# Cross-attention, then a dense and top-2 routed mixture-of-experts feed-forward

A Trainium2 kernel in raw Bass, and a series of changes to it. Each change is traced through the code, then its result is given.

The kernel works on 32 blocks of 128 tokens, taken as 8 groups of 4; `bodies` runs a prologue, one body per group and a tail on each engine but SP, overlapping attention for one group with projection, normalisation and routing for its neighbours. Small matmul results pass one at a time through `ps_stage`, counted by `stage_filled` and `stage_copied`, while scores, exponentials and attention outputs use `ps_score`, `ps_st` and `ps_att`. Pool scatters each token's payload into the DRAM table `rows`, two DMAs per block, counted by `scattered`. Afterwards a dense feed-forward and then NT routed tiles run as a pipeline of `layer1`, `relu` (split between the scalar and vector engines) and `layer2`, ordered by `hid_filled`, `relu_s`, `relu_v`, `y_filled` and `y_ready`. Pool writes each routed tile into `expert_out`, counted by `y_sent`, and the SP queue moves rows in and results out.

## The inputs

The reference program's inputs, by name, type and shape:

~~~text
x: float32 [32, 128, 128]
ctx_768: float32 [32, 128, 96]
L0_xattn_Wq: float32 [128, 128]
L0_xattn_bq: float32 [128]
L0_xattn_Wk: float32 [96, 128]
L0_xattn_bk: float32 [128]
L0_xattn_Wv: float32 [96, 128]
L0_xattn_bv: float32 [128]
L0_xattn_Wo: float32 [128, 128]
L0_xattn_bo: float32 [128]
L0_ffn_Wr: float32 [128, 2]
L0_ffn_br: float32 [2]
L0_ffn_Wg: float32 [128, 8]
L0_ffn_bg: float32 [8]
L0_ffn_W1: float32 [8, 128, 512]
L0_ffn_b1: float32 [8, 512]
L0_ffn_W2: float32 [8, 512, 128]
L0_ffn_b2: float32 [8, 128]
L0_ffn_D1: float32 [128, 512]
L0_ffn_d1b: float32 [512]
L0_ffn_D2: float32 [512, 128]
L0_ffn_d2b: float32 [128]
~~~

## The kernel

This version passes the check below. Parts that the changes do not touch are left out, as marked.

~~~python
from contextlib import ExitStack
import concourse.bass as bass
from concourse import mybir
ALU = mybir.AluOpType
ACT = mybir.ActivationFunctionType
AX = mybir.AxisListType
F32 = mybir.dt.float32
F32R = mybir.dt.float32r
F16 = mybir.dt.float16
I32 = mybir.dt.int32
U32 = mybir.dt.uint32
P = 128
CLAMP = 10000.0
EPS = 1e-5
TINY_EXPONENT = 87.0
TINY = 1.6458115e-38
WSCALE = 16.0
def cross_attention_moe(nc, x, ctx_in, wq, bq, wk, bk, wv, bv, wo, bo, wr, br, wg, bg,
                        w1, b1, w2, b2, d1, d1b, d2, d2b, out):
    NB, _, C = x.shape
    CK = ctx_in.shape[2]
    H = 16
    D = C // H
    E = wg.shape[1]
    FF = w1.shape[2]
    FC = FF // P
    TOP = 2
    T = NB * P
    G = 4
    NG = NB // G
    GT = G * P
    HG = H // 4
    RD = E + 2
    ROW = C + 2 * E
    CAP = T + P
    NT = TOP * T // P + E
# ... lines 37 to 39 left out
    rows = nc.dram_tensor("routed_rows", (E * CAP + P, ROW), F32, kind="Internal").ap()
    expert_out = nc.dram_tensor("expert_out", (TOP * T, C), F32, kind="Internal").ap()
# ... lines 42 to 49 left out
    with ExitStack() as stack:
        def sb(name, shape, dt=F32):
            return stack.enter_context(nc.sbuf_tensor(name, shape, dt))
        def sem(name):
            return stack.enter_context(nc.semaphore(name))
# ... lines 55 to 145 left out
        y_at = sb("y_at", [P, 4], I32)
        y_back = v_sb[:, 0, :, :, :].rearrange("p s h d -> p (s h d)").rearrange("p (a s c) -> p a s c", a=2, s=G)
        ps_score = stack.enter_context(nc.psum_tensor("ps_score", [P, 2, 512], F32))
        ps_st = stack.enter_context(nc.psum_tensor("ps_st", [P, 2, 2, 512], F32))
        ps_stage = stack.enter_context(nc.psum_tensor("ps_stage", [P, 512], F32))
        ps_att = stack.enter_context(nc.psum_tensor("ps_att", [P, 512], F32))
        y_bank = (ps_stage, ps_att)
        def hid_bank(j, c):
            half_c, at = c // (FC // 2), c % (FC // 2)
            return ps_st[:, half_c, j % 2, at * P:(at + 1) * P]
        small_loaded = sem("small_loaded")
        x0_loaded = sem("x0_loaded")
        x_loaded = sem("x_loaded")
        ctx_loaded = [sem(f"ctx_loaded{i}") for i in range(2)]
        w1_loaded = [sem(f"w1_loaded{i}") for i in range(2)]
        ffn_loaded = sem("ffn_loaded")
# ... lines 162 to 210 left out
        PRE = ["ctxT", "xT", "q", "k", "v", "qr0", "qr1", "qr2", "qr3", "kr0", "kr1", "kr2", "kr3"]
        POST = ["attT", "wo", "tokT", "logits", "rank", "mixT", "bias"]
        GAPS = [
# ... lines 214 to 218 left out
        FULL = [name for slot in GAPS for gap in sorted(slot) for name in slot[gap]]
        NPRE, NPOST, NFULL = len(PRE), len(POST), len(FULL)
        SMALL = 14
        POOL_CONSTS, S_CONSTS, V_CONSTS = 27, 3, 13
        IDENT_AT = 8
        ROUTE, ROUTE_DIF, ROUTE_CHOSEN, ROUTE_MIX = 25, 10, 12, 20
        SENT = 16 * TOP * G
        FREE = 2
        def bodies(eng, prologue, body, tail):
            def no(base, names, turn=0):
                return {name: NFULL * turn + base + i for i, name in enumerate(names)}
            prologue(no(0, PRE))
            body(0, 0, -1, no(NPRE, PRE), True, False)
            with eng.Fori(0, (NG - 2) // 2) as i:
                for u in range(2):
                    body(2 * i + 1 + u, (1 + u) % 2, i, no(2 * NPRE + NFULL * u, FULL, 2 * i), True, True)
            body(NG - 1, 1, (NG - 2) // 2, no(2 * NPRE + NFULL * (NG - 2), POST), False, True)
            tail(NG - 1, 1, (NG - 1) // 2, no(2 * NPRE + NFULL * (NG - 2) + NPOST, POST))
        def in_gap(s, which, no):
            return [name for name in GAPS[s].get(which, []) if name in no]
        def hold(eng, s, value):
            eng.wait_ge(s, value)
            eng.nop(nofuse=True)
        block = stack.enter_context(nc.Block())
        @block.sync
        def _(sp):
            sp.dma_start(xs[:, 0:G, :], x_v[:, 0:G, :]).then_inc(x0_loaded, 16)
            sp.dma_start(ctx_sb[:, 0, :, :], ctx_v[:, 0:G, :]).then_inc(ctx_loaded[0], 16)
            def row(v, n=P):
                return v.rearrange("(a n) -> a n", a=1).to_broadcast([n, v.shape[0]])
# ... lines 249 to 257 left out
            sp.dma_start(ctx_sb[:, 1, :, :], ctx_v[:, G:2 * G, :]).then_inc(ctx_loaded[1], 16)
            sp.dma_start(xs[:, G:NB, :], x_v[:, G:NB, :]).then_inc(x_loaded, 16)
            sp.dma_start(w2_sb[:, 0:E * FC * C].rearrange("p (e c d) -> p e c d", e=E, c=FC), w2_v)\
              .then_inc(ffn_loaded, 16)
            sp.dma_start(w2_sb[:, E * FC * C:].rearrange("p (c d) -> p c d", c=FC), d2_v).then_inc(ffn_loaded, 16)
            with nc.allow_non_contiguous_dma(reason="hidden biases become columns"):
                sp.dma_start(b1_sb[:, 0:E * FC].rearrange("p (e c) -> p e c", e=E), b1_v).then_inc(ffn_loaded, 16)
                sp.dma_start(b1_sb[:, E * FC:], d1b_v).then_inc(ffn_loaded, 16)
            for e in range(E + 1):
                if e >= 2:
                    sp.wait_ge(w1_split, 3 * (e - 1))
                sp.dma_start(w1_raw[:, e % 2, :], w1_v[:, e, :] if e < E else d1).then_inc(w1_loaded[e % 2], 16)
            def load_ctx(g, par, copied):
                sp.wait_ge(stage_copied, copied)
                sp.dma_start(ctx_sb[:, par, :, :], ctx_v[:, bass.ds(G * g, G), :]).then_inc(ctx_loaded[par], 16)
            load_ctx(2, 0, 1)
            load_ctx(3, 1, NPRE + 1)
            with sp.Fori(0, (NG - 4) // 2) as i:
                for u in range(2):
                    load_ctx(2 * i + 4 + u, u, 2 * NFULL * i + 2 * NPRE + NFULL * u + 1)
            sp.wait_ge(table, 1)
            for e in range(E):
                r = sp.value_load(tab_pad[0:1, e:e + 1], min_val=0, max_val=E * CAP - P)
                sp.dma_start(rows[bass.ds(r, P), :], pad_rows[:, :]).then_inc(pads_written, 16)
            sp.wait_ge(pads_written, 16 * E)
            for j in range(4):
                sp.wait_ge(y_sent[j], 16)
            for par in range(2):
                sp.wait_ge(scattered[par], SENT * NG // 2 + 16)
            sp.wait_ge(table, 2)
            def load_rows(k, j, used):
                r = sp.value_load(tab_row[0:1, bass.ds(k, 1)], min_val=0, max_val=E * CAP)
                if used is not None:
                    sp.wait_ge(y_ready, used)
                sp.dma_start(row_sb[:, j, :], rows[bass.ds(r, P), :]).then_inc(row_loaded[j], 16)
            for j in range(4):
                load_rows(j, j, None)
            with sp.Fori(1, NT // 4) as it:
                for j in range(4):
                    load_rows(4 * it + j, j, 4 * it + (j - 3 + NB + FREE))
            for j in range(4):
                sp.wait_ge(y_sent[j], 16 * NT // 4 + 16)
            back_v = expert_out.rearrange("(b p t) c -> p b (t c)", p=P, t=TOP)
            def store(g):
                sp.wait_ge(sum2, g + 1)
                sp.dma_start(out_v[:, G * g:G * g + G, :], xs[:, G * g:G * g + G, :]).then_inc(stored, 16)
            for g in range(NG):
                if g >= 2:
# ... lines 306 to 309 left out
            store(NG - 1)
            sp.wait_ge(stored, 16 * NG)
        @block.gpsimd
        def _(pool):
            n = 0
            def made(ins):
                nonlocal n
                n += 1
                ins.then_inc(consts, 1)
            made(pool.memset(ident[:, :], 0.0))
            made(pool.memset(half[:, :], -0.5))
# ... lines 321 to 324 left out
            made(pool.memset(before[:, :], 1.0))
            pool.wait_ge(consts, n)
            made(pool.affine_select(out=ident[:, :], in_=ident[:, :], compare_op=ALU.not_equal, fill=1.0,
                                    base=0, pattern=[[-1, P]], channel_multiplier=1))
            assert n == IDENT_AT
            def rstd(which, g):
                hold(pool, ln_aggr[which], G * g + G)
                pool.tensor_scalar(ln_eps[:, which, :], ln_mv[:, which, :, 1], EPS, None, ALU.add)\
                    .then_inc(ln_inv[which], 1)
                pool.wait_ge(ln_inv[which], 2 * g + 1)
                pool.tensor_tensor(ln_rstd[:, which, :], ln_eps[:, which, :], half[:, :], ALU.pow)\
                    .then_inc(ln_inv[which], 1)
            rstd(0, 0)
            for r in range(3):
# ... lines 339 to 341 left out
            for r in range(0, P, 32):
                for low in range(2):
                    pool.wait_ge(consts, n)
                    made(pool.affine_select(out=pick_raw[:, :, :], in_=pick_raw[:, :, :], compare_op=ALU.not_equal,
                                            fill=1.0, base=-(r + HG * low), pattern=[[-1, HG], [0, P]],
# ... lines 347 to 361 left out
            assert n == POOL_CONSTS, n
            def add_bo(g):
                pool.wait_ge(xn_ready, G * g + G)
                pool.tensor_tensor(xs[:, bass.ds(G * g, G), :], xs[:, bass.ds(G * g, G), :],
                                   ob_row[:, :].unsqueeze(1).to_broadcast([P, G, C]), ALU.add).then_inc(xbo_ready, 1)
            def scatter(g, par):
                hold(pool, route, ROUTE * g + ROUTE)
                for s in range(G):
                    for t in range(TOP):
                        pool.indirect_dma_start(
                            rows, bass.IndirectOffsetOnAxis(ap=slot_at[:, par, s, t:t + 1], axis=0),
                            pay[:, par, s, :], None, bounds_check=E * CAP + P - 1, oob_is_err=False)\
                            .then_inc(scattered[par], 16)
            def split_w1():
                for e in range(E + 1):
                    pool.wait_ge(w1_loaded[e % 2], 16 * (e // 2 + 1))
                    raw, high = w1_raw[:, e % 2, :], w1_part[:, 0, e * FF:(e + 1) * FF]
                    pool.tensor_scalar(raw, raw, WSCALE, None, ALU.mult).then_inc(w1_split, 1)
                    pool.wait_ge(w1_split, 3 * e + 1)
                    pool.tensor_copy(high, raw).then_inc(w1_split, 1)
                    pool.wait_ge(w1_split, 3 * e + 2)
                    pool.tensor_tensor(w1_part[:, 1, e * FF:(e + 1) * FF], raw, high, ALU.subtract)\
                        .then_inc(w1_split, 1)
            pool.wait_ge(consts, POOL_CONSTS)
            piece = P // 8
            for i, s in enumerate(scattered + y_sent):
                at = slice(piece * i, piece * (i + 1) if i < 5 else P)
                pool.dma_start(rows[E * CAP + at.start:E * CAP + at.stop, :], pad_rows[at, :]).then_inc(s, 16)
            def prologue(no):
                pool.wait_ge(small_loaded, 16 * SMALL)
                add_bo(0)
            def body(g, par, half_g, no, pre, post):
                if pre:
                    rstd(0, g + 1)
                if post:
                    rstd(1, g - 1)
                if pre:
                    add_bo(g + 1)
                if post:
                    scatter(g - 1, 1 - par)
                else:
                    split_w1()
            def tail(g, par, half_g, no):
                rstd(1, g)
                scatter(g, par)
            bodies(pool, prologue, body, tail)
            with pool.Fori(0, NT // 4) as it:
                for j in range(4):
                    hold(pool, y_ready, 4 * it + (j + 1 + NB + FREE))
                    pool.indirect_dma_start(
                        expert_out, bass.IndirectOffsetOnAxis(ap=y_at[:, j:j + 1], axis=0), y_sb[:, j, :], None,
                        bounds_check=TOP * T - 1, oob_is_err=False).then_inc(y_sent[j], 16)
        def tiles(eng, n, step):
            with eng.Fori(0, n // 4 - 1) as it:
                for j in range(4):
                    step(4 * it + j, j, it, 2)
            for j in range(4):
                step(n - 4 + j, j, n // 4 - 1, 3 - j)
        @block.scalar
        def _(act):
            act.wait_ge(consts, IDENT_AT)
            act.copy(ident16[:, :], ident[:, :]).then_inc(consts_s, 1)
            act.wait_ge(small_loaded, 16 * SMALL)
# ... lines 425 to 427 left out
            def stage(name, g, no, par):
# ... lines 429 to 431 left out
                if name in ("q", "k"):
                    part, col, s = (q_part, qb_col, q_high) if name == "q" else (k_part, kb_col, k_high)
                    act.activation(part[:, 0, :], ps_stage[:, :], ACT.Identity, bias=col[:, :]).then_inc(s, 1)
                    return
                if name == "tokT":
                    dst = tokT[:, :, bass.ds(g * GT, GT)].rearrange("p h (s t) -> p s h t", s=G)
                    src = ps_stage[:, :].bitcast(F16).rearrange("p (s h t) -> p s h t", s=G, h=2)
                else:
# ... lines 440 to 443 left out
                        "kr": lambda: (k_rows[:, par, int(name[2]), :], ps_stage[:, :]),
                        "attT": lambda: (attT[:, :], ps_stage[:, :]),
                        "mixT": lambda: (mixT[:, :], ps_stage[0:E + 1, :]),
                    }[name.rstrip("0123")]()
                act.copy(dst, src).then_inc(stage_copied, 1)
            def token_high(g, par, sent):
                act.wait_ge(scattered[par], sent + 16)
                act.wait_ge(tok_ready, G * g + G)
                act.copy(pay[:, par, :, 0:C // 2].bitcast(F16), tok[:, :, :]).then_inc(tok_high, 1)
            def router_exp(g):
                act.wait_ge(route, ROUTE * g + ROUTE_DIF)
                act.activation(dif_exp[:, :, :, :], dif[:, :, :, :], ACT.Exp).then_inc(dif_exped, 1)
            def shift_copy(b, p):
                act.wait_ge(shift_turned, b + 1)
                act.copy(shiftT[:, p, :], ps_att[:, 0:P]).then_inc(shift_copied, 1)
            def prologue(no):
                for name in PRE:
                    stage(name, 0, no, 0)
                shift_copy(0, 0)
            def body(g, par, half_g, no, pre, post):
                for s in range(G):
                    b = G * g + s
                    def gap(which):
                        for name in in_gap(s, which, no):
                            stage(name, g + 1 if name in PRE else g - 1, no, 1 - par)
                    def exp(unit):
                        act.wait_ge(st_filled, 2 * b + unit + 1)
                        if post or s > 0:
                            act.wait_ge(pv_done, 2 * b + unit - 1)
                        act.activation(probs[:, unit, :, :].rearrange("p h t -> p (h t)"),
                                       ps_st[:, unit, :, :].rearrange("p j t -> p (j t)"), ACT.Exp)\
                            .then_inc(exp_done, 1)
# ... lines 476 to 485 left out
                    act.wait_ge(pv_done, 2 * b + 2)
                    act.copy(oT[:, :], ps_att[:, :]).then_inc(o_copied, 1)
                    gap("e")
                    gap("f")
                    if pre or s < G - 1:
                        shift_copy(b + 1, (s + 1) % 2)
            def tail(g, par, half_g, no):
                for name in POST:
                    stage(name, g, no, par)
                    if name == "wo":
                        token_high(g, par, SENT * half_g)
                    if name == "logits":
                        router_exp(g)
            bodies(act, prologue, body, tail)
            def relu(k, j, bias):
                act.wait_ge(hid_filled, k + 1)
                act.wait_ge(y_filled, k + 1)
                for c in range(FC // 2):
                    act.activation(hid[:, j % 2, c, :], hid_bank(j, c), ACT.Relu,
                                   bias=bias(c)).then_inc(relu_s, 1)
            def dense(k, j, it, more):
                if more > 0:
                    relu(k + 1, j + 1, dense_bias)
            def dense_bias(c):
                return b1_sb[:, E * FC + c:E * FC + c + 1]
# ... lines 511 to 515 left out
            def tile_copy(k, j):
                act.wait_ge(tile_filled, k + 1)
                act.wait_ge(hid_filled, NB + k - 1)
                act.copy(tileT[:, j % 2, :], ps_score[:, j % 2, 0:P].bitcast(F16)).then_inc(tile_copied, 1)
            def expert_relu(k, j):
                e = act.value_load(tab_e[0:1, bass.ds(k, 1)], min_val=0, max_val=E - 1)
                relu(NB + k, j, lambda c: b1_sb[:, bass.ds(e * FC + c, 1)])
            def expert(k, j, it, more):
                if more > 1:
                    tile_copy(k + 2, j)
                if more > 0:
                    expert_relu(k + 1, j + 1)
# ... lines 528 to 533 left out
        def _(pe):
            pe.wait_ge(consts, POOL_CONSTS)
            pe.wait_ge(consts_s, S_CONSTS)
            pe.wait_ge(consts_v, V_CONSTS)
            def score(b, unit, s, par):
                t = slice(s * P, (s + 1) * P)
                for m in range(HG):
                    for jj in range(2):
                        q4 = slice(64 * unit + 32 * jj, 64 * unit + 32 * jj + 32)
                        mm = pe.matmul(ps_score[:, jj, m * P:(m + 1) * P], q_rows[q4, par, m, t],
                                       k_rows[q4, par, m, t], start=True, stop=True, tile_position=(q4.start, 0))
                mm.then_inc(score_filled, 1)
            def scoreT(b, unit, s, par):
                t = slice(s * P, (s + 1) * P)
                for m in range(HG):
                    for jj in range(2):
                        q4 = slice(64 * unit + 32 * jj, 64 * unit + 32 * jj + 32)
                        to = ps_st[:, unit, jj, m * P:(m + 1) * P]
                        pe.matmul(to, k_rows[q4, par, m, t], q_rows[q4, par, m, t], start=True, stop=False,
                                  tile_position=(q4.start, 0))
                        mm = pe.matmul(to, pick[q4, m, :], shiftT[q4, s % 2, :], start=False, stop=True,
                                       tile_position=(q4.start, 0))
                mm.then_inc(st_filled, 1)
            def values(b, unit, s, par):
                pe.wait_ge(clamp_done, 2 * b + unit + 1)
                for m in range(HG):
                    for jj in range(2):
                        j = 2 * unit + jj
                        mm = pe.matmul(ps_att[32 * j:32 * j + 32, m * P:(m + 1) * P],
                                       v_sb[:, par, s, 4 * m + j, :], probs[:, unit, HG * jj + m, :],
                                       start=True, stop=True, tile_position=(0, 32 * j))
                mm.then_inc(pv_done, 1)
            def shift_turn(b, p):
                pe.wait_ge(shift_steps, 3 * b + 3)
                pe.transpose(ps_att[:, 0:P], shift_part[:, p, :, :].rearrange("p j r -> p (j r)").bitcast(F32),
                             ident[:, :]).then_inc(shift_turned, 1)
# ... lines 570 to 631 left out
            def prologue(no):
                for name in PRE:
                    stage(name, 0, no, 0, 16)
                pe.wait_ge(stage_copied, no["kr3"] + 1)
                score(0, 0, 0, 0)
                pe.wait_ge(max_done, 1)
                score(0, 1, 0, 0)
                shift_turn(0, 0)
            def body(g, par, half_g, no, pre, post):
                for s in range(G):
                    b = G * g + s
                    more = pre or s < G - 1
                    s1, par1 = (s + 1, par) if s < G - 1 else (0, 1 - par)
                    def gap(which):
                        for name in in_gap(s, which, no):
                            stage(name, g + 1 if name in PRE else g - 1, no, 1 - par, 16 * (half_g + 2))
                    def unit_free(unit):
                        if post or s > 0:
                            pe.wait_ge(exp_done, 2 * b + unit - 1)
# ... lines 651 to 657 left out
                    if more:
                        if s == G - 1:
                            pe.wait_ge(stage_copied, no["kr3"] + 1)
                        pe.wait_ge(max_done, 2 * b + 2)
                        score(b + 1, 0, s1, par1)
# ... lines 663 to 671 left out
                    for m in range(HG):
                        mm = pe.transpose(ps_att[:, m * P:(m + 1) * P], oT[:, m * P:(m + 1) * P], ident[:, :])
                    mm.then_inc(o_turned, 1)
                    gap("f")
                    if more:
                        pe.wait_ge(att_ready, b + 1)
                        shift_turn(b + 1, (s + 1) % 2)
            def tail(g, par, half_g, no):
                for name in POST:
                    stage(name, g, no, par, None)
            bodies(pe, prologue, body, tail)
            def layer1(k, j, e, x_high, x_low):
                pe.wait_ge(relu_s, 2 * k + 2)
                pe.wait_ge(relu_v, 2 * k + 2)
                for c in range(FC):
                    for i, (w, xp) in enumerate(((0, x_high), (0, x_low), (1, x_high))):
                        mm = pe.matmul(hid_bank(j, c), w1_part[:, w, bass.ds(e * FF + c * P, P)],
                                       xp, start=(i == 0), stop=(i == 2))
                mm.then_inc(hid_filled, 1)
            def layer2(k, j, e):
                pe.wait_ge(y_ready, k + 1)
                for i, c in enumerate((0, FC // 2, 1, FC // 2 + 1)):
                    pe.wait_ge(relu_s if c < FC // 2 else relu_v, 2 * k + c % (FC // 2) + 1 + FREE * FC // 2)
                    mm = pe.matmul(y_bank[j % 2][:, 0:C], hid[:, j % 2, c, :], w2_sb[:, bass.ds((e * FC + c) * C, C)],
                                   start=(i == 0), stop=(i == FC - 1))
                mm.then_inc(y_filled, 1)
            def dense_layer1(b, j):
                layer1(b, j, E, tokT[:, 0, bass.ds(b * P, P)], tokT[:, 1, bass.ds(b * P, P)])
            def dense(k, j, it, more):
                if more > 0:
                    dense_layer1(k + 1, j + 1)
                layer2(k, j, E)
            pe.wait_ge(w1_split, 3 * (E + 1))
            pe.wait_ge(ffn_loaded, 16 * 4)
            pe.wait_ge(exp_done, 2 * NB)
            pe.sem_inc(y_filled, FREE)
            dense_layer1(0, 0)
            pe.wait_ge(stage_copied, 2 * NPRE + NFULL * (NG - 2) + 2 * NPOST)
            pe.wait_ge(att_ready, NB)
            tiles(pe, NB, dense)
            def turn(k, j, it):
                pe.wait_ge(row_loaded[j % 4], 16 * it + 16)
                pe.wait_ge(tile_copied, k + 1)
                for h in range(2):
                    mm = pe.transpose(ps_score[:, j % 2, 0:P].bitcast(F16)[:, h * P:(h + 1) * P],
                                      row_sb[:, j % 4, h * C // 2:(h + 1) * C // 2].bitcast(F16), ident16[:, :])
                mm.then_inc(tile_filled, 1)
            def expert_layer1(k, j):
                e = pe.value_load(tab_e[0:1, bass.ds(k, 1)], min_val=0, max_val=E - 1)
                pe.wait_ge(tile_copied, k + 1 + FREE)
                layer1(NB + k, j, e, tileT[:, j % 2, 0:P], tileT[:, j % 2, P:2 * P])
            def expert(k, j, it, more):
                if more > 1:
                    turn(k + 2, j + 2, it + (j + 2) // 4)
                if more > 0:
                    expert_layer1(k + 1, j + 1)
                e = pe.value_load(tab_e[0:1, bass.ds(k, 1)], min_val=0, max_val=E - 1)
                layer2(NB + k, j, e)
            pe.wait_ge(table, 2)
            pe.wait_ge(max_done, 2 * NB)
            turn(0, 0, 0)
            turn(1, 1, 0)
            expert_layer1(0, 0)
            tiles(pe, NT, expert)
        @block.vector
        def _(dve):
            def ln(which, g):
                for s in range(G):
                    dve.bn_stats(ln_raw[:, which, s, :], xs[:, bass.ds(G * g + s, 1), :].rearrange("p a c -> p (a c)"))\
                       .then_inc(ln_stats[which], 1)
                hold(dve, ln_stats[which], G * g + G)
                for s in range(G):
                    dve.bn_aggr(ln_mv[:, which, s, :], ln_raw[:, which, s, :]).then_inc(ln_aggr[which], 1)
            def norm(which, g, to, done):
                dve.wait_ge(ln_inv[which], 2 * g + 2)
                for s in range(G):
                    dve.tensor_scalar(to[:, s, :], xs[:, bass.ds(G * g + s, 1), :].rearrange("p a c -> p (a c)"),
                                      ln_mv[:, which, s, 0:1], ln_rstd[:, which, s:s + 1],
                                      ALU.subtract, ALU.mult).then_inc(done, 1)
# ... lines 751 to 753 left out
            def made(ins):
                nonlocal n
                n += 1
                ins.then_inc(consts_v, 1)
# ... lines 758 to 762 left out
            dve.wait_ge(small_loaded, 16 * SMALL)
            dve.tensor_scalar(wr_sb[:, :], wr_sb[:, :], WSCALE, None, ALU.mult).then_inc(consts_v, 1)
            n += 1
            dve.wait_ge(consts_v, n)
# ... lines 767 to 769 left out
            made(dve.tensor_scalar(b2_sb[0:E, :], b2_sb[0:E, :], WSCALE, None, ALU.mult))
            dve.wait_ge(consts, POOL_CONSTS)
            made(dve.tensor_tensor(sel[:, 0, :], sel_raw[:, 0, :], sel_raw[:, 1, :], ALU.add))
            made(dve.tensor_copy(sel[:, 1, :], sel_raw[:, 2, :]))
# ... lines 774 to 778 left out
            def take_max(b, unit, p):
                dve.wait_ge(score_filled, 2 * b + unit + 1)
                dve.tensor_reduce(score_max[:, p, 2 * unit:2 * unit + 2, :],
                                  ps_score[:, :, :].rearrange("p j (m t) -> p j m t", m=HG), AX.X, ALU.max)\
                   .then_inc(max_done, 1)
            def shifts(b, p):
                dve.wait_ge(max_done, 2 * b + 2)
                dve.tensor_scalar(shift[:, p, :, :], score_max[:, p, :, :], CLAMP, floor_max, ALU.min, ALU.max)\
                   .then_inc(shift_steps, 1)
                dve.wait_ge(shift_steps, 3 * b + 1)
                dve.tensor_scalar(shift_part[:, p, :, 0:HG], shift[:, p, :, :], -1.0, None, ALU.mult)\
                   .then_inc(shift_steps, 1)
                dve.wait_ge(shift_steps, 3 * b + 2)
                dve.scalar_tensor_tensor(out=shift_part[:, p, :, HG:2 * HG], in0=shift[:, p, :, :], scalar=-1.0,
                                         in1=shift_part[:, p, :, 0:HG].bitcast(F32),
                                         op0=ALU.mult, op1=ALU.subtract).then_inc(shift_steps, 1)
            def clamp(b, unit):
                dve.wait_ge(exp_done, 2 * b + unit + 1)
                dve.tensor_scalar(probs[:, unit, :, :], probs[:, unit, :, :], 1.0, TINY, ALU.min, ALU.max)\
                   .then_inc(clamp_done, 1)
            def normalise(b, par, s):
                dve.wait_ge(o_turned, b + 1)
                turned = ps_att[:, :].rearrange("p (h r) -> p h r", r=32)
                dve.reciprocal(sums_inv[:, :], turned[:, :, D]).then_inc(sums_ready, 1)
                dve.wait_ge(sums_ready, b + 1)
                dve.tensor_tensor(att[:, par, s, :].rearrange("p (h d) -> p h d", d=D), turned[:, :, 0:D],
                                  sums_inv[:, :].unsqueeze(2).to_broadcast([P, H, D]), ALU.mult)\
                   .then_inc(att_ready, 1)
            def low(name, g, no):
                part, col, s = (q_part, qb_col, q_high) if name == "q" else (k_part, kb_col, k_high)
                dve.wait_ge(s, g + 1)
                dve.scalar_tensor_tensor(out=part[:, 1, :], in0=ps_stage[:, :], scalar=col[:, :],
                                         in1=part[:, 0, :].bitcast(F32), op0=ALU.add, op1=ALU.subtract)\
                   .then_inc(stage_copied, 1)
            def v_copy(no, par):
                dve.wait_ge(stage_filled, no["v"] + 1)
                dve.tensor_tensor(v_sb[:, par, :, :, 0:D], ps_stage[:, :].rearrange("p (s h d) -> p s h d", s=G, d=D),
                                  vb_row[:, :].rearrange("p (h d) -> p h d", d=D).unsqueeze(1)
                                  .to_broadcast([P, G, H, D]), ALU.add).then_inc(stage_copied, 1)
            def residual(name, g, no):
                dve.wait_ge(stage_filled, no[name] + 1)
                if name == "wo":
                    dve.wait_ge(xbo_ready, g + 1)
                xg = xs[:, bass.ds(G * g, G), :]
                dve.tensor_tensor(xg, ps_stage[:, :].rearrange("p (s c) -> p s c", s=G), xg, ALU.add)\
                   .then_inc(stage_copied, 1)
            def token_low(g, par):
                dve.wait_ge(tok_high, g + 1)
                dve.tensor_tensor(pay[:, par, :, C // 2:C].bitcast(F16), tok[:, :, :],
                                  pay[:, par, :, 0:C // 2].bitcast(F16), ALU.subtract).then_inc(tok_low, 1)
            class Route:
                def __init__(self, g, at):
                    self.g, self.at = g, at
                def did(self, ins):
                    ins.then_inc(route, 1)
                    self.at += 1
                def wait(self, at):
                    dve.wait_ge(route, ROUTE * self.g + at)
            def each_mask(v):
                return v.unsqueeze(3).to_broadcast([P, G, TOP, E])
            def choose(g, no):
                r = Route(g, 0)
                dve.wait_ge(stage_filled, no["logits"] + 1)
                dve.scalar_tensor_tensor(
                    out=lg[:, :, 8:8 + RD], in0=ps_stage[:, 0:16 * G].rearrange("p (s n) -> p s n", n=16)[:, :, 0:RD],
                    scalar=1.0 / WSCALE, in1=rb_row[:, :].unsqueeze(1).to_broadcast([P, G, RD]),
                    op0=ALU.mult, op1=ALU.add).then_inc(stage_copied, 1)
                hold(dve, stage_copied, no["logits"] + 1)
                for s in range(G):
                    r.did(dve.max(lg[:, s, 0:8], lg[:, s, 10:10 + E]))
                hold(dve, route, ROUTE * g + G)
                for s in range(G):
                    r.did(dve.max_index(top_at[:, s, :], lg[:, s, 0:8], lg[:, s, 10:10 + E]))
                pairs = lg[:, :, 0:16].rearrange("p s (a r) -> p s a r", a=2)
                r.did(dve.tensor_tensor(dif[:, :, :, 0], pairs[:, :, :, 1], pairs[:, :, :, 0], ALU.subtract))
                r.did(dve.tensor_tensor(dif[:, :, :, 1], pairs[:, :, :, 0], pairs[:, :, :, 1], ALU.subtract))
                assert r.at == ROUTE_DIF
                r.wait(8)
                for_e = expert_no[:, :].unsqueeze(1).unsqueeze(1).to_broadcast([P, G, TOP, E])
                r.did(dve.tensor_tensor(mask[:, :, :, :], each_mask(top_at[:, :, 0:TOP]), for_e, ALU.is_equal))
                r.wait(11)
                r.did(dve.tensor_tensor(chosen[:, :, :], mask[:, :, 0, :], mask[:, :, 1, :], ALU.add))
                assert r.at == ROUTE_CHOSEN
            def weigh(g, par):
                r = Route(g, ROUTE_CHOSEN)
                dve.wait_ge(dif_exped, g + 1)
                r.did(dve.tensor_scalar(dif_sum[:, :, :, :], dif_exp[:, :, :, :], 1.0, None, ALU.add))
                r.wait(13)
                r.did(dve.reciprocal(share[:, :, :, :], dif_sum[:, :, :, :]))
                r.wait(14)
                r.did(dve.scalar_tensor_tensor(out=wsh[:, :, :], in0=share[:, :, 0, :], scalar=1.0 / WSCALE,
                                               in1=share[:, :, 1, 0:1].to_broadcast([P, G, TOP]),
                                               op0=ALU.mult, op1=ALU.mult))
                r.did(dve.tensor_scalar(dense_w[:, bass.ds(G * g, G)], share[:, :, 1, 1], 1.0 / WSCALE, None, ALU.mult))
                r.did(dve.tensor_copy(mixw[:, :, E], share[:, :, 1, 1]))
                r.wait(15)
                r.did(dve.tensor_tensor(wmask[:, :, :, :], mask[:, :, :, :], each_mask(wsh[:, :, :]), ALU.mult))
                r.wait(18)
                r.did(dve.tensor_tensor(pay[:, par, :, C:C + E], wmask[:, :, 0, :], wmask[:, :, 1, :], ALU.add))
                r.did(dve.tensor_tensor(mixw[:, :, 0:E], wmask[:, :, 0, :], wmask[:, :, 1, :], ALU.add))
# ... lines 879 to 881 left out
            def place(g, par, no):
                r = Route(g, 21)
                dve.wait_ge(stage_filled, no["rank"] + 1)
                r.did(dve.tensor_tensor(pos[:, :, :], ps_stage[:, 0:E * G].rearrange("p (s e) -> p s e", s=G),
                                        count[:, :].unsqueeze(1).to_broadcast([P, G, E]), ALU.add))
                r.wait(22)
                r.did(dve.tensor_scalar(target0[:, :], target0[:, :], float(TOP * GT), None, ALU.add))
                dve.tensor_tensor(count[:, :], ps_stage[:, E * G:E * G + E], count[:, :], ALU.add)\
                   .then_inc(stage_copied, 1)
                r.did(dve.tensor_tensor(mpos[:, :, :, :], mask[:, :, :, :],
                                        pos[:, :, :].unsqueeze(2).to_broadcast([P, G, TOP, E]), ALU.mult))
                r.wait(24)
                with nc.allow_low_precision(reason="row numbers are exact in float32"):
                    r.did(dve.tensor_reduce(slot_at[:, par, :, :], mpos[:, :, :, :], AX.X, ALU.add))
                assert r.at == ROUTE
            def prologue(no):
                low("q", 0, no)
                low("k", 0, no)
                v_copy(no, 0)
                dve.wait_ge(x_loaded, 16)
                take_max(0, 0, 0)
                take_max(0, 1, 0)
                shifts(0, 0)
# ... lines 905 to 941 left out
            def tail(g, par, half_g, no):
                residual("wo", g, no)
                dve.wait_ge(stage_copied, no["wo"] + 1)
                ln(1, g)
                norm(1, g, tok, tok_ready)
                token_low(g, par)
                choose(g, no)
                weigh(g, par)
                place(g, par, no)
                residual("bias", g, no)
            bodies(dve, prologue, body, tail)
            dve.wait_ge(ffn_loaded, 16 * 4)
            dve.tensor_scalar(b1_sb[:, :], b1_sb[:, :], WSCALE, None, ALU.mult).then_inc(consts_v, 1)
            dve.wait_ge(consts_v, V_CONSTS + 1)
            dve.wait_ge(stage_copied, 2 * NPRE + NFULL * (NG - 2) + 2 * NPOST)
            dve.tensor_copy(tab_pad[:, :], count[0:1, :]).then_inc(table, 1)
            steps = 0
            def did(ins):
                nonlocal steps
                steps += 1
                ins.then_inc(tab_steps, 1)
                dve.wait_ge(tab_steps, steps)
            NE = NT + 4
# ... lines 965 to 983 left out
            did(dve.tensor_scalar(tab_e[:, :], tile_e[:, :], float(E - 1), None, ALU.min))
            dve.memset(shift[:, 0, 0, 0:1], 0.0).then_inc(table, 1)
            def relu(k, j, bias):
                dve.wait_ge(hid_filled, k + 1)
                dve.wait_ge(y_filled, k + 1)
                for c in range(FC // 2, FC):
                    dve.tensor_scalar(hid[:, j % 2, c, :], hid_bank(j, c), bias(c), 0.0,
                                      ALU.add, ALU.max).then_inc(relu_v, 1)
            def dense_bias(c):
                return b1_sb[:, E * FC + c:E * FC + c + 1]
            def dense(k, j, it, more):
                if more > 0:
                    relu(k + 1, j + 1, dense_bias)
                dve.wait_ge(y_filled, k + 1 + FREE)
                xb = xs[:, bass.ds(k, 1), :].rearrange("p a c -> p (a c)")
                dve.scalar_tensor_tensor(out=xb, in0=y_bank[j % 2][:, 0:C], scalar=dense_w[:, bass.ds(k, 1)],
                                         in1=xb, op0=ALU.mult, op1=ALU.add).then_inc(y_ready, 1)
            dve.sem_inc(relu_v, FREE * FC // 2)
            dve.sem_inc(y_ready, FREE)
            relu(0, 0, dense_bias)
            tiles(dve, NB, dense)
            def expert(k, j, it, more):
                if more > 0:
                    e1 = dve.value_load(tab_e[0:1, bass.ds(k + 1, 1)], min_val=0, max_val=E - 1)
                    relu(NB + k + 1, j + 1, lambda c: b1_sb[:, bass.ds(e1 * FC + c, 1)])
                e = dve.value_load(tab_e[0:1, bass.ds(k, 1)], min_val=0, max_val=E - 1)
                dve.wait_ge(y_sent[j], 16 * it + 16)
                dve.tensor_copy(y_at[:, j:j + 1], row_sb[:, j, bass.ds(e + (C + E), 1)].bitcast(I32)).then_inc(y_target, 1)
                dve.wait_ge(y_filled, NB + k + 1 + FREE)
                dve.tensor_scalar(y_sb[:, j, :], y_bank[j % 2][:, 0:C], row_sb[:, j, bass.ds(e + C, 1)], None,
                                  ALU.mult).then_inc(y_ready, 1)
            e0 = dve.value_load(tab_e[0:1, 0:1], min_val=0, max_val=E - 1)
            relu(NB, 0, lambda c: b1_sb[:, bass.ds(e0 * FC + c, 1)])
            tiles(dve, NT, expert)
            for g in range(NG):
                dve.wait_ge(back_loaded[g % 2], 16 * (g // 2 + 1))
# ... lines 1020 to 1023 left out
_INS = ['x', 'ctx_768', 'L0_xattn_Wq', 'L0_xattn_bq', 'L0_xattn_Wk', 'L0_xattn_bk', 'L0_xattn_Wv', 'L0_xattn_bv',
        'L0_xattn_Wo', 'L0_xattn_bo', 'L0_ffn_Wr', 'L0_ffn_br', 'L0_ffn_Wg', 'L0_ffn_bg', 'L0_ffn_W1', 'L0_ffn_b1',
        'L0_ffn_W2', 'L0_ffn_b2', 'L0_ffn_D1', 'L0_ffn_d1b', 'L0_ffn_D2', 'L0_ffn_d2b']
_OUTS = [((32, 128, 128), 'float32')]
def kernel(**inputs):
# ... lines 1029 to 1034 left out
    for name in _INS:
        a = _np.ascontiguousarray(inputs[name])
        arrays[f"in_{name}_dram"] = a
        args.append(nc.dram_tensor(f"in_{name}_dram", a.shape, _mybir.dt.from_np(a.dtype), kind="ExternalInput").ap())
    for i, (shape, dtype) in enumerate(_OUTS):
        dt = _mybir.dt.from_np(_np.dtype(dtype))
        args.append(nc.dram_tensor(f"out_{i}_dram", shape, dt, kind="ExternalOutput").ap())
# ... lines 1042 to 1046 left out
~~~

## The check

Each version is built for the chip and then run in the instruction-level simulator with its race detector on. The run must end, and the outputs must be finite and agree with the reference within bounds. A version can fail by a data race (a PSUM bank conflict among them), a semaphore race, a deadlock, NaN or inf, wrong values, a read of memory that it has not written, or a refusal by the build. The simulator fills memory that was never written with NaN and refuses most reads of bytes that still belong to an earlier tile.

## Change 1, to the kernel above

~~~diff
--- before.py
+++ after.py
@@ -279,11 +279,10 @@
             for e in range(E):
                 r = sp.value_load(tab_pad[0:1, e:e + 1], min_val=0, max_val=E * CAP - P)
                 sp.dma_start(rows[bass.ds(r, P), :], pad_rows[:, :]).then_inc(pads_written, 16)
-            sp.wait_ge(pads_written, 16 * E)
-            for j in range(4):
-                sp.wait_ge(y_sent[j], 16)
+            sp.dma_start(rows[E * CAP:E * CAP + P, :], pad_rows[:, :]).then_inc(pads_written, 16)
+            sp.wait_ge(pads_written, 16 * (E + 1))
             for par in range(2):
-                sp.wait_ge(scattered[par], SENT * NG // 2 + 16)
+                sp.wait_ge(scattered[par], SENT * NG // 2)
             sp.wait_ge(table, 2)
             def load_rows(k, j, used):
                 r = sp.value_load(tab_row[0:1, bass.ds(k, 1)], min_val=0, max_val=E * CAP)
@@ -296,7 +295,7 @@
                 for j in range(4):
                     load_rows(4 * it + j, j, 4 * it + (j - 3 + NB + FREE))
             for j in range(4):
-                sp.wait_ge(y_sent[j], 16 * NT // 4 + 16)
+                sp.wait_ge(y_sent[j], 16 * NT // 4)
             back_v = expert_out.rearrange("(b p t) c -> p b (t c)", p=P, t=TOP)
             def store(g):
                 sp.wait_ge(sum2, g + 1)
@@ -382,11 +381,6 @@
                     pool.wait_ge(w1_split, 3 * e + 2)
                     pool.tensor_tensor(w1_part[:, 1, e * FF:(e + 1) * FF], raw, high, ALU.subtract)\
                         .then_inc(w1_split, 1)
-            pool.wait_ge(consts, POOL_CONSTS)
-            piece = P // 8
-            for i, s in enumerate(scattered + y_sent):
-                at = slice(piece * i, piece * (i + 1) if i < 5 else P)
-                pool.dma_start(rows[E * CAP + at.start:E * CAP + at.stop, :], pad_rows[at, :]).then_inc(s, 16)
             def prologue(no):
                 pool.wait_ge(small_loaded, 16 * SMALL)
                 add_bo(0)
@@ -447,7 +441,7 @@
                     }[name.rstrip("0123")]()
                 act.copy(dst, src).then_inc(stage_copied, 1)
             def token_high(g, par, sent):
-                act.wait_ge(scattered[par], sent + 16)
+                act.wait_ge(scattered[par], sent)
                 act.wait_ge(tok_ready, G * g + G)
                 act.copy(pay[:, par, :, 0:C // 2].bitcast(F16), tok[:, :, :]).then_inc(tok_high, 1)
             def router_exp(g):
@@ -501,7 +495,7 @@
                 act.wait_ge(hid_filled, k + 1)
                 act.wait_ge(y_filled, k + 1)
                 for c in range(FC // 2):
-                    act.activation(hid[:, j % 2, c, :], hid_bank(j, c), ACT.Relu,
+                    act.activation(hid[:, j % 2, c, :], ps_st[:, 0, j % 2, c * P:(c + 1) * P], ACT.Relu,
                                    bias=bias(c)).then_inc(relu_s, 1)
             def dense(k, j, it, more):
                 if more > 0:
@@ -1007,7 +1001,7 @@
                     e1 = dve.value_load(tab_e[0:1, bass.ds(k + 1, 1)], min_val=0, max_val=E - 1)
                     relu(NB + k + 1, j + 1, lambda c: b1_sb[:, bass.ds(e1 * FC + c, 1)])
                 e = dve.value_load(tab_e[0:1, bass.ds(k, 1)], min_val=0, max_val=E - 1)
-                dve.wait_ge(y_sent[j], 16 * it + 16)
+                dve.wait_ge(y_sent[j], 16 * it)
                 dve.tensor_copy(y_at[:, j:j + 1], row_sb[:, j, bass.ds(e + (C + E), 1)].bitcast(I32)).then_inc(y_target, 1)
                 dve.wait_ge(y_filled, NB + k + 1 + FREE)
                 dve.tensor_scalar(y_sb[:, j, :], y_bank[j % 2][:, 0:C], row_sb[:, j, bass.ds(e + C, 1)], None,
~~~

The six Pool DMAs that fill the last block of `rows` give way to one SP DMA counted on `pads_written`, the `scattered` and `y_sent` thresholds lose their 16, and the scalar `relu` spells out its `ps_st` slice. Two things are to be checked: whether `pad_rows` is complete when the SP DMA reads it, and whether every lowered `scattered` and `y_sent` threshold equals the increments of the DMAs it guards.

`sp.dma_start(rows[E * CAP:E * CAP + P, :], pad_rows[:, :])` follows E DMAs that read the same `pad_rows[:, :]` behind `sp.wait_ge(table, 1)`. The vector engine increments `table` only after its own `dve.wait_ge(consts, POOL_CONSTS)`, the 27 counts that the deleted Pool DMAs waited for, so the source is complete. The targets are disjoint, since `max_val=E * CAP - P` stops the loop's blocks at row E * CAP. The wait for `16 * (E + 1)` covers all E + 1 DMAs before `load_rows`.

One `scatter` issues G * TOP = 8 DMAs, so SENT = 128 counts. Each parity owns 4 of the 8 groups: 512, which is `SENT * NG // 2`. In `tail`, `sent` is 128 * 3 = 384, exactly groups 1, 3 and 5. `y_sent[j]` gains 16 per Pool trip, and the DMA of tile 4 * it + j waits for that tile's own `y_ready`, so `16 * it` means every earlier one landed; `16 * NT // 4` is all of them. In the scalar `relu`, c is 0 or 1, where `hid_bank` yields the same slice.

Verdict: it passes the check.

Result: the version passed the check.

## Change 2, on top of change 1

~~~diff
--- before.py
+++ after.py
@@ -495,7 +495,7 @@
                 act.wait_ge(hid_filled, k + 1)
                 act.wait_ge(y_filled, k + 1)
                 for c in range(FC // 2):
-                    act.activation(hid[:, j % 2, c, :], ps_st[:, 0, j % 2, c * P:(c + 1) * P], ACT.Relu,
+                    act.activation(hid[:, j % 2, c, :], hid_bank(j, c), ACT.Relu,
                                    bias=bias(c)).then_inc(relu_s, 1)
             def dense(k, j, it, more):
                 if more > 0:
@@ -700,8 +700,6 @@
             pe.wait_ge(exp_done, 2 * NB)
             pe.sem_inc(y_filled, FREE)
             dense_layer1(0, 0)
-            pe.wait_ge(stage_copied, 2 * NPRE + NFULL * (NG - 2) + 2 * NPOST)
-            pe.wait_ge(att_ready, NB)
             tiles(pe, NB, dense)
             def turn(k, j, it):
                 pe.wait_ge(row_loaded[j % 4], 16 * it + 16)
~~~

The scalar `relu` reads through `hid_bank` again, and the tensor engine no longer waits on `stage_copied` and `att_ready` before its dense tiles. Two things are to be checked: whether the `y_ready` wait in `layer2` places its first writes to `ps_stage` and `ps_att` after the last attention-phase reads of both, and whether each `tokT` block is written before `dense_layer1` reads it.

`layer2(0, 0, E)` starts with `pe.wait_ge(y_ready, k + 1)`, and the first counts on `y_ready` are the 2 from `dve.sem_inc(y_ready, FREE)`. That line stands behind `dve.wait_ge(stage_copied, 2 * NPRE + NFULL * (NG - 2) + 2 * NPOST)`, one count for every stage from prologue to tail. The last `ps_stage` read of each stage carries such a count; for q and k it follows the scalar engine's read through `q_high` and `k_high`, and in `place`, which reads twice, it follows `r.wait(22)`. The `ps_att` reads, `act.copy(oT[:, :], ps_att[:, :])`, `shift_copy` and `normalise`, belong to the prologue and the bodies and precede the tail's counted instructions on strict FIFO queues. Tiles 0 and 1 therefore write banks no longer in use. Tile 2 needs `y_ready` at 3, which is tile 0's read in `dense`.

`dense_layer1(0, 0)` waits for `relu_v` at 2 before its matmuls. The vector `relu` cannot supply it, because it waits for `hid_filled`. Only `dve.sem_inc(relu_v, FREE * FC // 2)` can, and it too stands behind the full `stage_copied` count. The scalar engine's `tokT` copies are part of that count, so all 8 groups are written before block 0 is read.

Verdict: it passes the check.

Result: the version passed the check.

## Change 3, on top of change 1

~~~diff
--- before.py
+++ after.py
@@ -327,7 +327,7 @@
                                     base=0, pattern=[[-1, P]], channel_multiplier=1))
             assert n == IDENT_AT
             def rstd(which, g):
-                hold(pool, ln_aggr[which], G * g + G)
+                pool.wait_ge(ln_aggr[which], G * g + G)
                 pool.tensor_scalar(ln_eps[:, which, :], ln_mv[:, which, :, 1], EPS, None, ALU.add)\
                     .then_inc(ln_inv[which], 1)
                 pool.wait_ge(ln_inv[which], 2 * g + 1)
@@ -364,7 +364,7 @@
                 pool.tensor_tensor(xs[:, bass.ds(G * g, G), :], xs[:, bass.ds(G * g, G), :],
                                    ob_row[:, :].unsqueeze(1).to_broadcast([P, G, C]), ALU.add).then_inc(xbo_ready, 1)
             def scatter(g, par):
-                hold(pool, route, ROUTE * g + ROUTE)
+                pool.wait_ge(route, ROUTE * g + ROUTE)
                 for s in range(G):
                     for t in range(TOP):
                         pool.indirect_dma_start(
@@ -401,7 +401,7 @@
             bodies(pool, prologue, body, tail)
             with pool.Fori(0, NT // 4) as it:
                 for j in range(4):
-                    hold(pool, y_ready, 4 * it + (j + 1 + NB + FREE))
+                    pool.wait_ge(y_ready, 4 * it + (j + 1 + NB + FREE))
                     pool.indirect_dma_start(
                         expert_out, bass.IndirectOffsetOnAxis(ap=y_at[:, j:j + 1], axis=0), y_sb[:, j, :], None,
                         bounds_check=TOP * T - 1, oob_is_err=False).then_inc(y_sent[j], 16)
@@ -495,7 +495,7 @@
                 act.wait_ge(hid_filled, k + 1)
                 act.wait_ge(y_filled, k + 1)
                 for c in range(FC // 2):
-                    act.activation(hid[:, j % 2, c, :], ps_st[:, 0, j % 2, c * P:(c + 1) * P], ACT.Relu,
+                    act.activation(hid[:, j % 2, c, :], hid_bank(j, c), ACT.Relu,
                                    bias=bias(c)).then_inc(relu_s, 1)
             def dense(k, j, it, more):
                 if more > 0:
~~~

Three `hold` calls on Pool, in `rstd`, `scatter` and the expert loop, become plain `wait_ge` calls without the `nop`, and the scalar `relu` reads through `hid_bank`. Two things are to be checked: whether each `indirect_dma_start` in `scatter` reads `slot_at` and `pay` only after `route` reaches its threshold, and whether the one in the expert loop reads `y_at` and `y_sb` only after `y_ready` does.

`scatter` now has `pool.wait_ge(route, ROUTE * g + ROUTE)` directly before its DMAs. The vector engine adds 25 counts to `route` per group, and the 25th is the `tensor_reduce` that writes `slot_at`, as `assert r.at == ROUTE` records. In `tail` the order is `token_low`, `choose`, `weigh`, `place`; `token_low` itself waits for `tok_high`, the scalar engine's half of `pay`. Both halves of the token and the routing columns are thus written before that reduce. The Trainium skill's DMA page says a wait is done by the issuing sequencer before the DMA is dispatched, so `wait_ge` alone orders these reads; the `nop` in `hold` supplies no count.

In the expert loop the threshold is 4 * it + j + 1 + 32 + 2. `y_ready` holds 2 from FREE, 32 from `dense` and one per routed tile, so it is reached by the write of `y_sb[:, j, :]` for tile 4 * it + j. The copy into `y_at` stands earlier in the same strict FIFO. `rstd` keeps its threshold of four `bn_aggr` per group, and `hid_bank(j, c)` for c below 2 is the replaced slice.

Verdict: it passes the check.

Result: the version passed the check.

## Change 4, on top of change 2

~~~diff
--- before.py
+++ after.py
@@ -149,10 +149,6 @@
         ps_st = stack.enter_context(nc.psum_tensor("ps_st", [P, 2, 2, 512], F32))
         ps_stage = stack.enter_context(nc.psum_tensor("ps_stage", [P, 512], F32))
         ps_att = stack.enter_context(nc.psum_tensor("ps_att", [P, 512], F32))
-        y_bank = (ps_stage, ps_att)
-        def hid_bank(j, c):
-            half_c, at = c // (FC // 2), c % (FC // 2)
-            return ps_st[:, half_c, j % 2, at * P:(at + 1) * P]
         small_loaded = sem("small_loaded")
         x0_loaded = sem("x0_loaded")
         x_loaded = sem("x_loaded")
@@ -495,7 +491,7 @@
                 act.wait_ge(hid_filled, k + 1)
                 act.wait_ge(y_filled, k + 1)
                 for c in range(FC // 2):
-                    act.activation(hid[:, j % 2, c, :], hid_bank(j, c), ACT.Relu,
+                    act.activation(hid[:, j % 2, c, :], ps_st[:, 0, j % 2, c * P:(c + 1) * P], ACT.Relu,
                                    bias=bias(c)).then_inc(relu_s, 1)
             def dense(k, j, it, more):
                 if more > 0:
@@ -679,14 +675,14 @@
                 pe.wait_ge(relu_v, 2 * k + 2)
                 for c in range(FC):
                     for i, (w, xp) in enumerate(((0, x_high), (0, x_low), (1, x_high))):
-                        mm = pe.matmul(hid_bank(j, c), w1_part[:, w, bass.ds(e * FF + c * P, P)],
+                        mm = pe.matmul(ps_st[:, 0, j % 2, c * P:(c + 1) * P], w1_part[:, w, bass.ds(e * FF + c * P, P)],
                                        xp, start=(i == 0), stop=(i == 2))
                 mm.then_inc(hid_filled, 1)
             def layer2(k, j, e):
                 pe.wait_ge(y_ready, k + 1)
                 for i, c in enumerate((0, FC // 2, 1, FC // 2 + 1)):
                     pe.wait_ge(relu_s if c < FC // 2 else relu_v, 2 * k + c % (FC // 2) + 1 + FREE * FC // 2)
-                    mm = pe.matmul(y_bank[j % 2][:, 0:C], hid[:, j % 2, c, :], w2_sb[:, bass.ds((e * FC + c) * C, C)],
+                    mm = pe.matmul(ps_st[:, 1, j % 2, 0:C], hid[:, j % 2, c, :], w2_sb[:, bass.ds((e * FC + c) * C, C)],
                                    start=(i == 0), stop=(i == FC - 1))
                 mm.then_inc(y_filled, 1)
             def dense_layer1(b, j):
@@ -979,7 +975,7 @@
                 dve.wait_ge(hid_filled, k + 1)
                 dve.wait_ge(y_filled, k + 1)
                 for c in range(FC // 2, FC):
-                    dve.tensor_scalar(hid[:, j % 2, c, :], hid_bank(j, c), bias(c), 0.0,
+                    dve.tensor_scalar(hid[:, j % 2, c, :], ps_st[:, 0, j % 2, c * P:(c + 1) * P], bias(c), 0.0,
                                       ALU.add, ALU.max).then_inc(relu_v, 1)
             def dense_bias(c):
                 return b1_sb[:, E * FC + c:E * FC + c + 1]
@@ -988,7 +984,7 @@
                     relu(k + 1, j + 1, dense_bias)
                 dve.wait_ge(y_filled, k + 1 + FREE)
                 xb = xs[:, bass.ds(k, 1), :].rearrange("p a c -> p (a c)")
-                dve.scalar_tensor_tensor(out=xb, in0=y_bank[j % 2][:, 0:C], scalar=dense_w[:, bass.ds(k, 1)],
+                dve.scalar_tensor_tensor(out=xb, in0=ps_st[:, 1, j % 2, 0:C], scalar=dense_w[:, bass.ds(k, 1)],
                                          in1=xb, op0=ALU.mult, op1=ALU.add).then_inc(y_ready, 1)
             dve.sem_inc(relu_v, FREE * FC // 2)
             dve.sem_inc(y_ready, FREE)
@@ -1002,7 +998,7 @@
                 dve.wait_ge(y_sent[j], 16 * it)
                 dve.tensor_copy(y_at[:, j:j + 1], row_sb[:, j, bass.ds(e + (C + E), 1)].bitcast(I32)).then_inc(y_target, 1)
                 dve.wait_ge(y_filled, NB + k + 1 + FREE)
-                dve.tensor_scalar(y_sb[:, j, :], y_bank[j % 2][:, 0:C], row_sb[:, j, bass.ds(e + C, 1)], None,
+                dve.tensor_scalar(y_sb[:, j, :], ps_st[:, 1, j % 2, 0:C], row_sb[:, j, bass.ds(e + C, 1)], None,
                                   ALU.mult).then_inc(y_ready, 1)
             e0 = dve.value_load(tab_e[0:1, 0:1], min_val=0, max_val=E - 1)
             relu(NB, 0, lambda c: b1_sb[:, bass.ds(e0 * FC + c, 1)])
~~~

`hid_bank` and `y_bank` are removed; all hidden columns now go to `ps_st[:, 0, j % 2]` and the second-layer output to `ps_st[:, 1, j % 2, 0:C]`. Two things are to be checked: whether the scalar and vector `relu` accesses to one `ps_st` bank are free of conflict, and whether each `layer2` write to `ps_st[:, 1, j % 2, 0:C]` follows the last read of that bank's previous contents.

`layer2` has four chunks and stops at FC - 1, so FC is 4 and one tile's hidden columns fill `ps_st[:, 0, j % 2]`: 4 * 128 fp32 values, one 2 KiB bank. The scalar `relu` takes c = 0 and 1, columns 0 to 255; the vector `relu` takes c = 2 and 3, columns 256 to 511, both on all 128 partitions. Each waits only for `hid_filled` and `y_filled` at k + 1. Neither waits for `relu_s` or `relu_v`, so once the tensor engine increments, both may read the bank together. In the version it starts from, `half_c` put the two pairs in different banks. The Trainium skill's PSUM page records that two engines reading one bank and quadrant collide even on disjoint columns, so the chip is harmed too.

`layer2` writes `ps_st[:, 1, j % 2, 0:C]` after `y_ready` reaches k + 1; with FREE = 2 that is tile k - 2 read out, and `pe.wait_ge(exp_done, 2 * NB)` clears the attention phase. This place holds. The unordered pair of `ps_st` reads in `relu` is a data race.

Verdict: it fails with a data race.

Result: the version failed with a data race.

~~~text
PsumBankConflict: PSUM bank conflict (core 0): DVE READ(ps_st) and the earlier Activation READ(ps_st) both use PSUM bank 2, partitions 0-31, and nothing orders them: the earlier instruction is Activation instruction #268 and engine DVE is only synchronized with Activation instructions through #267. Two engines may not access one 2048-byte PSUM bank within the same 32-partition quadrant at the same time, reads included and whether or not their bytes overlap (here partitions 0-127 on Activation and 0-127 on DVE): the bank is one single-ported RAM per partition and the hardware does not arbitrate. On trn2 the NEFF runs to completion and NRT reports TRAINIUM_NC_ERROR_TYPE_PSUM_COLLISION (NRT_EXEC_COMPLETED_WITH_ERR, code 1004), a colliding read can return corrupted data and a colliding Activation or DVE write is mostly dropped; measured for every pairing of a PE write, an Activation read or write and a DVE read or write in one block, clean across quadrants and across banks. Order the two with a semaphore wait, or put them on different banks. (neuron-cc's scheduler fences such pairs, in a pass concourse does not run; Tile serializes the accesses to each PSUM bank.)
[cut]
~~~

## Change 5, on top of change 2

~~~diff
--- before.py
+++ after.py
@@ -731,8 +731,8 @@
                 for s in range(G):
                     dve.bn_stats(ln_raw[:, which, s, :], xs[:, bass.ds(G * g + s, 1), :].rearrange("p a c -> p (a c)"))\
                        .then_inc(ln_stats[which], 1)
-                hold(dve, ln_stats[which], G * g + G)
                 for s in range(G):
+                    dve.wait_ge(ln_stats[which], G * g + s + 1)
                     dve.bn_aggr(ln_mv[:, which, s, :], ln_raw[:, which, s, :]).then_inc(ln_aggr[which], 1)
             def norm(which, g, to, done):
                 dve.wait_ge(ln_inv[which], 2 * g + 2)
@@ -835,11 +835,11 @@
                     out=lg[:, :, 8:8 + RD], in0=ps_stage[:, 0:16 * G].rearrange("p (s n) -> p s n", n=16)[:, :, 0:RD],
                     scalar=1.0 / WSCALE, in1=rb_row[:, :].unsqueeze(1).to_broadcast([P, G, RD]),
                     op0=ALU.mult, op1=ALU.add).then_inc(stage_copied, 1)
-                hold(dve, stage_copied, no["logits"] + 1)
+                dve.wait_ge(stage_copied, no["logits"] + 1)
                 for s in range(G):
                     r.did(dve.max(lg[:, s, 0:8], lg[:, s, 10:10 + E]))
-                hold(dve, route, ROUTE * g + G)
                 for s in range(G):
+                    r.wait(s + 1)
                     r.did(dve.max_index(top_at[:, s, :], lg[:, s, 0:8], lg[:, s, 10:10 + E]))
                 pairs = lg[:, :, 0:16].rearrange("p s (a r) -> p s a r", a=2)
                 r.did(dve.tensor_tensor(dif[:, :, :, 0], pairs[:, :, :, 1], pairs[:, :, :, 0], ALU.subtract))
~~~

On the vector engine the `hold` calls in `ln` and `choose` are replaced by plain waits, with one wait per `s` before each `bn_aggr` and each `max_index`. Two things are to be checked: whether `ln_stats[which]` at `G * g + s + 1` means `ln_raw[:, which, s, :]` is complete, and whether everything that `max` and `max_index` read from `lg` is written by the time their waits pass.

`ln` issues four `bn_stats` per group, each adding one to `ln_stats[which]`, so group g starts from 4 * g and block s brings the count to `G * g + s + 1`. The Trainium skill's PSUM page describes the vector queue as strict FIFO with updates fired on completion. A later block's count therefore cannot stand in for block s, and `bn_aggr` reads a finished `ln_raw[:, which, s, :]`. At s = 3 the wait equals the old `G * g + G`.

In `choose`, `lg[:, :, 8:8 + RD]` is written by the `scalar_tensor_tensor` that makes the logits count, and `dve.wait_ge(stage_copied, no["logits"] + 1)` keeps that threshold. RD is E + 2, so columns 10 to 9 + E, which `max` reads, lie inside. The four `max` give `route` counts 1 to 4 of the group, and all are queued before any `max_index`. `r.wait(s + 1)` thus means `lg[:, s, 0:8]` is written. The `dif` subtractions read columns 0, 1, 8 and 9 of every s, and they follow `r.wait(4)`.

Verdict: it passes the check.

Result: the version passed the check.

## Change 6, on top of change 2

~~~diff
--- before.py
+++ after.py
@@ -700,6 +700,8 @@
             pe.wait_ge(exp_done, 2 * NB)
             pe.sem_inc(y_filled, FREE)
             dense_layer1(0, 0)
+            pe.wait_ge(stage_copied, 2 * NPRE + NFULL * (NG - 2) + 2 * NPOST)
+            pe.wait_ge(att_ready, NB)
             tiles(pe, NB, dense)
             def turn(k, j, it):
                 pe.wait_ge(row_loaded[j % 4], 16 * it + 16)
~~~

Two tensor-engine waits, on `stage_copied` and on `att_ready`, are added between `dense_layer1(0, 0)` and the dense tiles. Two things are to be checked: whether the scalar and vector engines' increments bring `stage_copied` to `2 * NPRE + NFULL * (NG - 2) + 2 * NPOST` and `att_ready` to `NB`, and whether those increments can all occur without any tensor-engine work issued after the waits.

`bodies` numbers the stages: two PRE lists, NFULL for each of NG - 2 = 6 loop bodies, then two POST lists. The tail's POST starts at `2 * NPRE + NFULL * (NG - 2) + NPOST`, so its last name, `bias`, brings the count to exactly the awaited value. Each stage gives one increment: q and k in `low`, v in `v_copy`, logits in `choose`, rank in `place`, wo and bias in `residual`, the rest in the scalar `act.copy(dst, src)`. `normalise` adds one to `att_ready` per block, and 8 groups of 4 make NB = 32.

The tensor engine's share of all this, the stages and the `o_turned` transposes, is issued inside `bodies(pe, prologue, body, tail)`, ahead of the new waits. Moreover `dense_layer1(0, 0)` has already waited for `relu_v` at 2. Before any hidden tile exists, that comes only from `dve.sem_inc(relu_v, FREE * FC // 2)`, behind the vector engine's own wait for the same `stage_copied` total. The first new wait is thus already met, and the last `normalise` precedes the tail in the vector queue, so no circle through later matmuls exists.

Verdict: it passes the check.

Result: the version passed the check.
